# A change to a kernel

A Trainium2 kernel in raw Bass. Each change is traced through the code before it is run; then its result is given, and at the end why.

## The inputs

From the reference program:

~~~python
kernel_name = 'mk_gnn_ffn_d2_gnn_r32_0a91ad'
~~~

The reference program's inputs, by name, type and shape:

~~~text
x: float32 [3125, 256]
src: int32 [50000]
dst: int32 [50000]
edge_type_16: int32 [50000]
L0_gnn_W_self: float32 [3, 256, 256]
L0_gnn_W_neigh: float32 [3, 256, 256]
L0_gnn_bias: float32 [3, 256]
L0_ffn_gamma: float32 [256]
L0_ffn_beta: float32 [256]
L0_ffn_Wr: float32 [256, 8]
L0_ffn_br: float32 [8]
L0_ffn_W1: float32 [8, 256, 512]
L0_ffn_b1: float32 [8, 512]
L0_ffn_W2: float32 [8, 512, 256]
L0_ffn_b2: float32 [8, 256]
L1_gnn_relvectors: float32 [16, 256]
L1_gnn_w_ih: float32 [768, 256]
L1_gnn_w_hh: float32 [768, 256]
L1_gnn_b_ih: float32 [768]
L1_gnn_b_hh: float32 [768]
L1_ffn_gate_w: float32 [256, 16]
L1_ffn_gate_b: float32 [16]
L1_ffn_w1: float32 [16, 256, 512]
L1_ffn_b1: float32 [16, 512]
L1_ffn_w2: float32 [16, 512, 256]
L1_ffn_b2: float32 [16, 256]
L1_ffn_gamma: float32 [256]
L1_ffn_beta: float32 [256]
~~~

## The kernel

This version passes the check below. Parts that the changes do not touch are left out, as marked.

~~~python
from contextlib import ExitStack
import numpy as np
import concourse.bass as bass
from concourse import mybir
F32 = mybir.dt.float32
F16 = mybir.dt.float16
I32 = mybir.dt.int32
ALU = mybir.AluOpType
ACT = mybir.ActivationFunctionType
AX = mybir.AxisListType
P = 128
N_NODES = 3125
D = 256
KD = D // P
N_EDGES = 50000
N_REL = 16
NT = -(-N_NODES // P)
NP = NT * P
LAST = N_NODES - (NT - 1) * P
REL_ROW = -(-LAST // 32) * 32
EROWS = 80
ECOLS = N_EDGES // EROWS
BLOCK = 125
KB = ECOLS // BLOCK
NBLOCK = N_EDGES // BLOCK
WIN = 5
NWIN = 640
WG = NWIN // P
SUB = 4
BANKS = 3
WSTEP = SUB * BANKS
# ... lines 32 to 42 left out
LO_SCALE = 2048.0
BANK = 512
# ... lines 45 to 52 left out
def max_tiles(experts):
    return 2 * NP // P + experts
# ... lines 55 to 62 left out
        def sem(name):
            self.held.append(self.nc.alloc_semaphore(tag + name))
            return self.held[-1]
# ... lines 66 to 69 left out
    first = max(1, -(-behind // n))
# ... lines 71 to 80 left out
def early(t):
    return isinstance(t, int) and t < 0
def rows(t):
    return bass.ds(t * P, P)
def used_rows(t, whole=False):
    return slice(0, REL_ROW) if isinstance(t, int) and t == NT - 1 and not whole else slice(0, P)
def tile_of(a, t):
    return a[:, bass.ds(t, 1), :].rearrange("p a d -> p (a d)")
def uses(b, n=2):
    return (NT - b + n - 1) // n
# ... lines 91 to 94 left out
def build_counts(nc, ins, cst, dr):
    with ExitStack() as ctx:
        sb = lambda n, s, d=F32: ctx.enter_context(nc.sbuf_tensor(n, s, d))
        sem = cst.semaphores.stage("graph_")
        pb = lambda n: ctx.enter_context(nc.psum_tensor(n, [P, BANK], F32))
# ... lines 100 to 102 left out
        at = 6 * ECOLS
# ... lines 104 to 111 left out
        base = sb("base", [P, NWIN])
# ... lines 113 to 115 left out
        first = sb("first", [EROWS, KB])
        block_no, block_i = sb("block_no", [P, WG]), sb("block_i", [P, WG], I32)
        inside, begin, begin_i = sb("inside", [P, WG]), sb("begin", [P, WG]), sb("begin_i", [P, WG], I32)
        key_row, key_place, key_rel, key_node = (sb(f"key_{n}", [P, NWIN], F16) for n in ("row", "place", "rel", "node"))
# ... lines 120 to 125 left out
        zeros = sb("zeros", [P, D])
# ... lines 127 to 132 left out
        ps = [pb(f"ps_counts{i}") for i in range(2 * BANKS)]
# ... lines 134 to 137 left out
        consts, slow_consts, zeroed, filled = sem("consts"), sem("slow_consts"), sem("zeroed"), sem("filled")
# ... lines 139 to 162 left out
        with nc.Block() as block:
            @block.sync
            def _(sp):
                sp.dma_start(raw[:, 1], ins["dst"].rearrange("(p e) -> p e", p=EROWS)).then_inc(dst_loaded, 16)
                sp.dma_start(raw[:, 0], ins["src"].rearrange("(p e) -> p e", p=EROWS)).then_inc(edge_loaded, 16)
# ... lines 168 to 172 left out
                load_layer(sp, ins, cst, 0)
                for g in range(WG):
# ... lines 175 to 181 stand in the diff
                    out, pattern, base=base, channel_multiplier=step, allow_small_or_imprecise_dtypes=True)
                nc.gpsimd.memset(tail[:], TAG + (NOWHERE << 16)).then_inc(padded, 1)
                iota(base[:], [[WIN, NWIN]])
# ... lines 185 to 504 left out
        sb = lambda n, s, d=F32: ctx.enter_context(nc.sbuf_tensor(tag + n, s, d))
        sem = cst.semaphores.stage(tag)
        weights, bias, w_loaded = cst.layer_weights, cst.layer_bias, cst.layer_loaded
        w_count = 16 * LAYER_LOADS * (layer + 1)
        B = 4
        h = cst.layer_rows[0:B]
        hn = [sb(f"hn{b}", [P, D])[:] for b in range(2)] if norm else h
# ... lines 512 to 514 left out
        small = [sb(f"small{b}", [P, 10]) for b in range(2)]
# ... lines 516 to 519 left out
        stored = [sem(f"stored{b}") for b in range(2)]
        var_ready, std_ready, normed = sem("var_ready"), sem("std_ready"), sem("normed")
# ... lines 522 to 632 left out
def aggregate(nc, ins, cst, dr, tag, parts, target, relu=False, residual=None, mixture=None,
              next_layer=None):
    with ExitStack() as ctx:
        sb = lambda n, s, d=F32: ctx.enter_context(nc.sbuf_tensor(tag + n, s, d))
        pair = lambda n, s, d=F32: [sb(f"{n}{b}", s, d) for b in range(2)]
        bank = lambda n, s: [ctx.enter_context(nc.psum_tensor(tag + f"{n}{b}", s, F32)) for b in range(2)]
        sem = cst.semaphores.stage(tag)
        own, total, out = cst.layer_rows[0:2], pair("total", [P, D]), pair("out", [P, D])
        ps = bank("ps", [P, 2 * D])
        loaded = [sem(f"loaded{b}") for b in range(2)]
        stored = [sem(f"stored{b}") for b in range(2)]
        summed, taken, ready = sem("summed"), sem("taken"), sem("ready")
# ... lines 645 to 653 left out
            var_ready, std_ready = ([sem(f"{n}{i}") for i in range(2)] for n in ("var_ready", "std_ready"))
# ... lines 655 to 658 left out
        with nc.Block() as block:
            @block.sync
            def _(sp):
                def load(t, b):
                    sp.dma_start(own[b], dr.own[rows(t), :]).then_inc(loaded[b], 16)
                    if residual is not None:
# ... lines 665 to 671 stand in the diff
                    sp.dma_start(target[rows(t), :], out[b][:]).then_inc(stored[b], 16)
# ... lines 673 to 797 left out
def score_rows(nc, cst, dr, tag, x, stats, E, router, router_bias, tokens, logit, beta):
    with ExitStack() as ctx:
        sb = lambda n, s, d=F32: ctx.enter_context(nc.sbuf_tensor(tag + n, s, d))
        bank = lambda n, s: [ctx.enter_context(nc.psum_tensor(tag + f"{n}{b}", s, F32)) for b in range(2)]
        sem = cst.semaphores.stage(tag)
        weights, bias = sb("router", [P, KD, E]), sb("bias", [P, E])
        dev, inv = sb("dev", [P, NT]), sb("inv", [P, NT])
        B = 4
        xn = [sb(f"xn{b}", [P, D]) for b in range(B)]
# ... lines 807 to 809 left out
        w_loaded, std_ready, normed, kept, stored = sem("w_loaded"), sem("std_ready"), sem("normed"), sem("kept"), sem("stored")
# ... lines 811 to 813 left out
        with nc.Block() as block:
            @block.sync
            def _(sp):
                sp.dma_start(weights[:], router.rearrange("(k p) e -> p k e", p=P)).then_inc(w_loaded, 16)
                sp.dma_start(bias[:], router_bias.partition_broadcast(P)).then_inc(w_loaded, 16)
                sp.dma_start(shift[:], beta.partition_broadcast(P)).then_inc(shift_loaded, 16)
# ... lines 820 to 828 stand in the diff
                def score(u, b):
# ... lines 830 to 885 left out
def route(nc, cst, dr, tag, E, logit, plan, expert_weights):
    with ExitStack() as ctx:
        sb = lambda n, s, d=F32: ctx.enter_context(nc.sbuf_tensor(tag + n, s, d))
        sem = cst.semaphores.stage(tag)
        pb = lambda n, s: ctx.enter_context(nc.psum_tensor(tag + n, s, F32))
        MT = plan.token.shape[1]
        BITS = P.bit_length() - 1
        HALF = NP // 2
        expert_no = sb("expert_no", [P, NT, E])
        first_of = sb("first_of", [P, E, NT])
        top = [sb(f"top{c}", [P, NT]) for c in range(2)]
        least = sb("least", [P, NT])
        key = sb("key", [P, NT, E])
        chosen = sb("chosen", [P, 2, NT, E])
        either = sb("either", [P, NT, E])
        ratio = sb("ratio", [P, NT])
# ... lines 902 to 906 left out
        base = sb("base", [P, E])
# ... lines 908 to 911 left out
        number = sb("number", [P, P, NT], F16)
# ... lines 913 to 927 stand in the diff
                sp.dma_start(expert_weights.b1_rows[:], expert_weights.b1.rearrange("e (k p) -> (e k) p", p=P)).then_inc(
# ... lines 929 to 934 stand in the diff
                act.wait_ge(gap_ready, 1)
                nc.scalar.activation(ratio[:], ratio[:], ACT.Exp).then_inc(exp_ready, 1)
# ... lines 937 to 949 left out
            def _(dve):
                dve.wait_ge(consts, 1)
                wide = lambda a: a.unsqueeze(2).to_broadcast([P, NT, E])
                for c in range(2):
# ... lines 954 to 963 left out
                    if c == 0:
                        nc.vector.scalar_tensor_tensor(logit[:], chosen[:, c], -3e38, logit[:], ALU.mult, ALU.add)
                        dve.drain()
                nc.vector.tensor_tensor(either[:], chosen[:, 0], chosen[:, 1], ALU.add).then_inc(picked, 1)
# ... lines 968 to 973 stand in the diff
                dve.drain()
                nc.vector.tensor_scalar(tiles_i[:], upto[:, :, NT - 1], float(P - 1), None, ALU.add)
# ... lines 976 to 1010 left out
                for c in range(2):
                    nc.vector.tensor_tensor(at_place[c][:], number[:], to_all(slot_at[0][:, c], P), ALU.is_equal)
                    if c > 0:
                        dve.drain()
# ... lines 1015 to 1042 stand in the diff
                                                                         allow_small_or_imprecise_dtypes=True)
                iota(expert_no[:], [[0, NT], [1, E]], 0)
                nc.gpsimd.memset(ones[:], 1.0)
                nc.gpsimd.memset(first_of[:], 1.0)
# ... lines 1047 to 1054 stand in the diff
                        ap=plan.token[:, b:b + 1], axis=0)).then_inc(expert_weights.fetch_done[b], 16)
def open_experts(ctx, nc, cst, tag, experts, w1, w2, b1, buffers, shelf=()):
    weights = Weights()
    sb = lambda n, s: ctx.enter_context(nc.sbuf_tensor(tag + n, s, F32))
    sem = cst.semaphores.stage(tag)
    homes = list(shelf) + [sb(f"rows{b}", [P, KH * D])[:] for b in range(2 * buffers - len(shelf))]
# ... lines 1061 to 1067 stand in the diff
def load_expert(sp, weights, e, b):
    sp.dma_start(weights.up[b], weights.w1[bass.ds(e, 1)].rearrange("a (k p) h -> p (a k) h", p=P)).then_inc(
# ... lines 1070 to 1076 stand in the diff
        pb = lambda n, s: ctx.enter_context(nc.psum_tensor(tag + n, s, F32))
        E, B = weights.experts, weights.buffers
# ... lines 1079 to 1081 left out
        b2_all = sb("b2_all", [P, E, D])
        fetched, fetch_done = weights.fetched, weights.fetch_done
        x, x_ready = sb("x", [P, D]), sem("x_ready")
        index_ready, fetch_begun, fetch_ready = sem("index_ready"), sem("fetch_begun"), sem("fetch_ready")
        index, row = (sb(n, [P, 2], I32) for n in ("index", "row"))
# ... lines 1087 to 1098 stand in the diff
            _, (start, end) = nc.values_load_multi_w_load_instructions(
                plan.bounds[0:1, bass.ds(e, 1), :].rearrange("p e c -> p (e c)"), engines=[engine.engine],
# ... lines 1101 to 1106 left out
        with nc.Block(no_gpsimd_drain=True) as block:
# ... lines 1108 to 1118 left out
            def _(pool):
                total = pool.value_load(plan.bounds[0:1, E - 1, 1:2], min_val=1, max_val=most)
                pool.sem_inc(y_free, 2)
                def fetch(k, b):
# ... lines 1123 to 1126 left out
                    pool.sem_inc(fetch_begun, 1)
                    pool.indirect_dma_start(fetched[:, b, :], None, dr.tokens, bass.IndirectOffsetOnAxis(
                        ap=index[:, b:b + 1], axis=0)).then_inc(fetch_done[b], 16)
                def store(k, b):
                    first = isinstance(k, int) and k == 0 and b == 0
                    if not first:
                        pool.wait_ge(y_stored, k * 32 + b * 16)
                        pool.sem_inc(y_free, 1)
# ... lines 1135 to 1142 stand in the diff
                    fetch(1, b)
# ... lines 1144 to 1154 left out
            def _(pe):
# ... lines 1156 to 1163 left out
                def step(e, k, b, start, end):
                    with pe.Fori(start, end) as q:
                        pe.wait_ge(w_loaded[b], k * 32 + 32)
                        pe.wait_ge(xT_ready, q + 1)
                        for c in range(KH):
                            for i in range(KD):
                                last = nc.tensor.matmul(ps_h[c][:, 0:P], up[b][:, i, c * P:(c + 1) * P], xT[:, i, :],
# ... lines 1171 to 1177 stand in the diff
                            last = nc.tensor.matmul(ps_y[:, 0:D], hT[:, c, :], down[b][:, c, :],
# ... lines 1179 to 1182 left out
            def _(act):
# ... lines 1184 to 1187 left out
                def step(e, k, b, start, end):
                    with act.Fori(start, end) as q:
                        for c in range(KH):
                            act.wait_ge(h_ready, q * KH + (c + 1))
                            nc.scalar.activation(hT[:, c, :], ps_h[c][:, 0:P], function,
# ... lines 1193 to 1233 stand in the diff
        tag = "relate_"
        sb = lambda n, s, d=F32: ctx.enter_context(nc.sbuf_tensor(tag + n, s, d))
# ... lines 1236 to 1251 stand in the diff
        summed, red_ready = sem("summed"), sem("red_ready")
        loop = lambda engine, step: tile_loop(engine, step, n=B, ahead=2, behind=2)
        buffer = lambda k, b: (k * 2 + b // 2, b % 2)
# ... lines 1255 to 1261 left out
        with nc.Block() as block:
            @block.sync
# ... lines 1264 to 1294 stand in the diff
            def _(pool):
                nc.gpsimd.memset(parts[REL_ROW:P, NT - 1, :], 0.0).then_inc(cleared, 1)
# ... lines 1297 to 1322 left out
            def _(act):
# ... lines 1324 to 1348 left out
                nc.scalar.copy(parts[rels, NT - 1, 0:D], vectors[rels, :]).then_inc(v_hi_ready, 1)
                act.wait_ge(v_rest_ready, 1)
                nc.scalar.activation(parts[rels, NT - 1, D:2 * D], rest[0][rels, :], ACT.Copy,
# ... lines 1352 to 1361 stand in the diff
                    nc.vector.reciprocal(small[b][:, 9:10], small[b][:, 8:9]).then_inc(inverted, 1)
                def remain(u, b):
                    dve.wait_ge(hi_ready, u + 1)
                    if not early(u - 2):
                        dve.wait_ge(lo_ready, u - 1)
                    nc.vector.tensor_tensor(rest[b][:], hn[b][:], tile_of(parts, u)[:, 0:D], ALU.subtract).then_inc(rest_ready, 1)
                def step(k, b):
                    t = k * B + b
# ... lines 1370 to 1399 stand in the diff
                remain(NT - 1, d)
                dve.wait_ge(v_hi_ready, 1)
                dve.wait_ge(v_loaded, 16)
                nc.vector.tensor_tensor(rest[0][rels, :], vectors[rels, :], parts[rels, NT - 1, 0:D],
# ... lines 1404 to 1443 stand in the diff
                    if past(t + 1):
                        sp.dma_start(output[t * P:N_NODES, :], out[b % 2][0:LAST, :]).then_inc(stored[b % 2], 16)
                    else:
                        sp.dma_start(output[rows(t), :], out[b % 2][:]).then_inc(stored[b % 2], 16)
                for b in range(B):
                    load(b, b)
                    if b == 0:
                        sp.dma_start(scale[:], gamma.partition_broadcast(P)).then_inc(w_loaded, 16)
                tile_loop(sp, step, n=B, ahead=B, behind=2)
                for b in range(2):
                    sp.wait_ge(stored[b], 16 * uses(b))
            @block.scalar
            def _(act):
                nc.scalar.preload_act_table(ACT.Sqrt)
                def step(k, b):
                    act.wait_ge(var_ready, k * B + b + 1)
                    norm_root(nc, cst, small[b % 2]).then_inc(std_ready, 1)
# ... lines 1461 to 1468 stand in the diff
                    nc.vector.reciprocal(small[b][:, 9:10], small[b][:, 8:9]).then_inc(inverted, 1)
                def last_of(u, use, b):
                    if not early(u - 2):
                        dve.wait_ge(stored[b], use * 16)
                    nc.vector.scalar_tensor_tensor(out[b][:], normal[b][:], small[b][:, 9:10], tile_of(base, u), ALU.mult,
# ... lines 1474 to 1506 stand in the diff
    for i, n in enumerate(("L1_gnn_w_ih", "L1_gnn_w_hh")):
        sp.dma_start(w_rows[:, i], ins[n].rearrange("(g p) d -> p g d", p=P)).then_inc(cst.gru_rows_loaded, 16)
def gru(nc, ins, cst, dr, w_rows, sums, states, source, result, stats):
    G = 3 * D
    GC = G // P
    with ExitStack() as ctx:
        sb = lambda n, s, d=F32: ctx.enter_context(nc.sbuf_tensor("gru_" + n, s, d))
        sem = cst.semaphores.stage("gru_")
        pb = lambda n, s: ctx.enter_context(nc.psum_tensor("gru_" + n, s, F32))
        B = 4
# ... lines 1517 to 1520 left out
        before = [sb(f"before{b}", [P, D]) for b in range(B)]
# ... lines 1522 to 1528 left out
        taken = [sb(f"taken{b}", [P, D]) for b in range(2)]
# ... lines 1530 to 1545 left out
        with nc.Block() as block:
# ... lines 1547 to 1617 left out
            def _(dve):
# ... lines 1619 to 1624 left out
                def finish(t, d):
                    dve.wait_ge(new_ready, t + 1)
                    nc.vector.tensor_tensor(taken[d][:], taken[d][:], new[d][:], ALU.mult)
                    dve.drain()
                    out = result[:, bass.ds(t, 1), :].rearrange("p a d -> p (a d)")
                    nc.vector.tensor_tensor(out, taken[d][:], kept[d][:], ALU.add)
                    dve.drain()
                    nc.vector.bn_stats(partial[:], out)
                    dve.drain()
                    nc.vector.bn_aggr(moments[d][:], partial[:])
                    dve.drain()
                    nc.vector.tensor_copy(tile_of(stats, t), moments[d][:])
# ... lines 1637 to 1656 left out
                finish(NT - 1, (NT - 1) % 2)
# ... lines 1658 to 1668 stand in the diff
        cst.semaphores = Semaphores(nc)
        cst.ident, cst.ones, cst.before = sb("ident", [P, P]), sb("ones", [P, P]), sb("before", [P, P])
        cst.eps = sb("eps", [P, 1])
        w_rows = sb("gru_rows", [P, 2, 3 * KD, D])
        with ExitStack() as graph:
# ... lines 1674 to 1678 left out
            if True:
# ... lines 1680 to 1685 left out
                with nc.sbuf_tensor("parts", [P, NT, 2 * D], F16) as parts:
                    sources, targets = (dr.x0, dr.h1, dr.h2), (dr.h1, dr.h2, dr.x1)
                    for layer in range(LAYERS):
                        project(nc, ins, cst, dr, layer, sources[layer], parts)
                        last = layer == LAYERS - 1
                        aggregate(nc, ins, cst, dr, f"agg{layer}_", parts, targets[layer], relu=not last,
                                  residual=dr.x0 if last else None, next_layer=None if last else layer + 1,
                                  mixture=(E0, ins["L0_ffn_Wr"], ins["L0_ffn_br"], ins["L0_ffn_gamma"], ins["L0_ffn_beta"],
                                           logit0) if last else None)
# ... lines 1695 to 1703 stand in the diff
                cst.semaphores.clear()
                with ExitStack() as matrices:
                    weights = open_experts(matrices, nc, cst, "experts0_", E0, ins["L0_ffn_W1"], ins["L0_ffn_W2"],
                                           ins["L0_ffn_b1"], 2, shelf=[
# ... lines 1708 to 1720 stand in the diff
            logit1 = mix.enter_context(nc.sbuf_tensor("logit1", [P, NT, E1], F32))
            score_rows(nc, cst, dr, "score1_", x3, stats3, E1, ins["L1_ffn_gate_w"], ins["L1_ffn_gate_b"], tokens, logit1,
                       ins["L1_ffn_beta"])
# ... lines 1724 to 1731 stand in the diff
    from concourse import bacc
    from concourse.bass_utils import run_bass_kernel_spmd
    nc = bacc.Bacc("TRN2", target_bir_lowering=False, num_devices=1)
    arrays, ins = {}, {}
# ... lines 1736 to 1738 left out
        ins[name] = nc.dram_tensor(f"in_{name}", a.shape, mybir.dt.from_np(a.dtype), kind="ExternalInput").ap()
# ... lines 1740 to 1743 left out
~~~

## The check

Each version is built for the chip and then run in the instruction-level simulator with its race detector on. The run must end, and the outputs must be finite and agree with the reference within bounds. A version can fail by a data race, a semaphore race, a deadlock, NaN or inf, wrong values, a read of memory that it has not written, or a refusal by the build. The simulator fills memory that was never written with NaN and refuses most reads of bytes that still belong to an earlier tile. The race detector takes semaphore waits and drains, with what follows from them, as order. Queue order serves between TensorE's matmuls and transposes, except in the row-tile case below; on another engine it does not order a compute instruction's write after an earlier compute instruction's read, whatever the distance. It also counts as data races, when nothing orders them, two engines on one PSUM bank and 32-partition quadrant, reads included; two matmuls from different row tiles of one tiling mode into one bank and quadrant; and two Pool instructions in which different Q7 cores both read or both write the same 16 partitions, the cores being counted from each operand's start partition. A wait on an engine's compute instruction covers its earlier compute instructions. Most reads of SBUF or PSUM bytes last written under another tensor's name are refused, padding included.

## Change 1, to the kernel above

~~~diff
--- before.py
+++ after.py
@@ -175,7 +175,9 @@
                     sp.wait_ge(edges_loaded[g], 16)
                 sp.dma_start(dr.x0[0:N_NODES, :], ins["x"]).then_inc(filled, 16)
                 sp.dma_start(dr.x0[N_NODES:NP, :], zeros[0:NP - N_NODES, :]).then_inc(filled, 16)
-                sp.wait_ge(filled, 16 * 2)
+                for total in (dr.x1, dr.mixed):
+                    sp.dma_start(total[NP:NP + P, :], zeros[:]).then_inc(filled, 16)
+                sp.wait_ge(filled, 16 * 4)
             @block.gpsimd
             def _(pool):
                 iota = lambda out, pattern, base=0, step=0: nc.gpsimd.iota(
@@ -665,7 +667,7 @@
                         sp.dma_start(before[b], residual[rows(t), :]).then_inc(loaded[b], 16)
                 def store_tokens(u, b):
                     sp.wait_ge(normed, u + 1)
-                    sp.dma_start(dr.tokens[rows(u), :], xn[b][:]).then_inc(tokens_stored[b], 16)
+                    sp.dma_start(dr.tokens[rows(u), 0:D], xn[b][:]).then_inc(tokens_stored[b], 16)
                 def step(k, b):
                     t = k * 2 + b
                     sp.wait_ge(ready, t + 1)
@@ -820,9 +822,10 @@
                 def step(k, b):
                     t = k * B + b
                     sp.wait_ge(kept, t + 1)
-                    sp.dma_start(dr.tokens[rows(t), :], tile_of(tokens, t)).then_inc(stored, 16)
+                    sp.dma_start(dr.tokens[rows(t), 0:D], tile_of(tokens, t)).then_inc(stored, 16)
+                    sp.dma_start(dr.mixed[rows(t), :], tile_of(tokens, t)).then_inc(stored, 16)
                 loop(sp, step)
-                sp.wait_ge(stored, 16 * NT)
+                sp.wait_ge(stored, 32 * NT)
             @block.tensor
             def _(pe):
                 pe.wait_ge(w_loaded, 32)
@@ -913,15 +916,16 @@
         token_no, token_code = sb("token_no", [P, NT], F16), sb("token_code", [P, NT], F16)
         at_place = [sb(f"at_place{c}", [P, P, NT], F16) for c in range(2)]
         token_at = [sb("token_at0", [P, MT, NT], F16)[:], number[:, 0:MT, :]]
-        code, second, empty, free_row = (a[:].rearrange("p t e -> p (t e)")[:, i * MT:(i + 1) * MT]
-                                         for a in (key, expert_no) for i in range(2))
+        code, empty, free_row = (a[:].rearrange("p t e -> p (t e)")[:, i * MT:(i + 1) * MT]
+                                 for a, i in ((key, 0), (key, 1), (expert_no, 0)))
         spare_row = sb("spare_row", [P, 1])
         ps_rank, ps_sum = pb("ps_rank", [P, BANK]), pb("ps_sum", [P, BANK])
         ps_token = [pb(f"ps_token{c}", [P, BANK]) for c in range(2)]
         consts, numbered = sem("consts"), sem("numbered")
         gap_ready, exp_ready, picked, summed, ranked, placed, tokens_known = (
             sem("gap_ready"), sem("exp_ready"), sem("picked"), sem("summed"), sem("ranked"), sem("placed"), sem("tokens_known"))
-        token_ready = sem("token_ready")
+        token_ready, weights_ready, weights_stored = sem("token_ready"), sem("weights_ready"), sem("weights_stored")
+        weight = sb("weight", [P, NT, 2])
         with nc.Block(no_gpsimd_drain=True) as block:
             @block.sync
             def _(sp):
@@ -929,6 +933,8 @@
                     expert_weights.b1_loaded, 16)
                 for b in range(expert_weights.buffers):
                     load_expert(sp, expert_weights, b, b)
+                sp.wait_ge(weights_ready, 1)
+                sp.dma_start(dr.tokens[:, D:D + 2].rearrange("(t p) c -> p t c", p=P), weight[:]).then_inc(weights_stored, 16)
             @block.scalar
             def _(act):
                 nc.scalar.preload_act_table(ACT.Exp)
@@ -968,6 +974,12 @@
                 nc.vector.tensor_tensor(ratio[:], top[1][:], top[0][:], ALU.subtract).then_inc(gap_ready, 1)
                 dve.wait_ge(numbered, 1)
                 nc.vector.scalar_tensor_tensor(token_code[:], token_no[:], 0.0, token_no[:], ALU.is_ge, ALU.add)
+                dve.wait_ge(exp_ready, 1)
+                nc.vector.tensor_scalar(least[:], ratio[:], 1.0, None, ALU.add)
+                dve.drain()
+                nc.vector.reciprocal(weight[:, :, 0], least[:])
+                dve.drain()
+                nc.vector.tensor_tensor(weight[:, :, 1], weight[:, :, 0], ratio[:], ALU.mult).then_inc(weights_ready, 1)
                 dve.wait_ge(summed, 1)
                 nc.vector.tensor_tensor_scan(upto[:].rearrange("p e t -> p (e t)"), first_of[:].rearrange("p e t -> p (e t)"),
                                              ps_sum[:, 0:NT * E], 0.0, ALU.mult, ALU.add)
@@ -1015,28 +1027,21 @@
                     nc.vector.tensor_tensor(token_at[c], number[:, 0:MT, :], to_all(slot_at[1][:, c], MT), ALU.is_equal)
                     dve.drain()
                     nc.vector.tensor_tensor(token_at[c], token_at[c], to_all(token_code[:], MT), ALU.mult).then_inc(placed, 1)
-                dve.wait_ge(exp_ready, 1)
-                nc.vector.tensor_scalar(least[:], ratio[:], 1.0, None, ALU.add)
-                dve.drain()
-                nc.vector.reciprocal(plan.weight[0][:], least[:])
-                dve.drain()
-                nc.vector.tensor_tensor(plan.weight[1][:], plan.weight[0][:], ratio[:], ALU.mult)
                 dve.wait_ge(tokens_known, 1)
                 nc.vector.tensor_copy(code, ps_token[0][:, 0:MT])
                 dve.drain()
                 dve.wait_ge(tokens_known, 2)
                 nc.vector.tensor_tensor(code, ps_token[1][:, 0:MT], code, ALU.add)
-                nc.vector.tensor_scalar(second, ps_token[1][:, 0:MT], 0.0, float(NP), ALU.not_equal, ALU.mult)
+                nc.vector.tensor_scalar(plan.second[:], ps_token[1][:, 0:MT], 0.0, None, ALU.not_equal)
+                nc.vector.tensor_scalar(plan.first[:], ps_token[1][:, 0:MT], 0.0, None, ALU.is_equal)
                 dve.drain()
                 nc.vector.tensor_scalar(empty, code, 0.0, float(HALF), ALU.is_le, ALU.add)
                 nc.vector.tensor_scalar(free_row, code, 0.0, spare_row[:, 0:1], ALU.is_equal, ALU.mult)
                 dve.drain()
                 nc.vector.scalar_tensor_tensor(plan.token[:], code, -1.0, empty, ALU.add, ALU.add).then_inc(token_ready, 1)
-                nc.vector.tensor_tensor(second, second, free_row, ALU.add)
-                dve.drain()
-                nc.vector.tensor_tensor(code, code, empty, ALU.add)
-                dve.drain()
-                nc.vector.scalar_tensor_tensor(plan.row[:], code, -1.0, second, ALU.add, ALU.add)
+                nc.vector.tensor_tensor(free_row, free_row, empty, ALU.add)
+                dve.drain()
+                nc.vector.scalar_tensor_tensor(plan.row[:], code, -1.0, free_row, ALU.add, ALU.add)
             @block.gpsimd
             def _(pool):
                 iota = lambda out, pattern, step, base=0: nc.gpsimd.iota(out, pattern, base=base, channel_multiplier=step,
@@ -1047,8 +1052,9 @@
                 pool.drain()
                 nc.gpsimd.memset(first_of[:, :, 0:1], 0.0).then_inc(consts, 1)
                 iota(token_no[:], [[P, NT]], 1, -HALF)
-                iota(spare_row[:], [[0, 1]], 1, 2 * NP - HALF)
+                iota(spare_row[:], [[0, 1]], 1, NP - HALF)
                 iota(number[:], [[1, P], [0, NT]], 0).then_inc(numbered, 1)
+                pool.wait_ge(weights_stored, 16)
                 pool.wait_ge(token_ready, 1)
                 for b in range(2):
                     pool.indirect_dma_start(expert_weights.fetched[:, b, :], None, dr.tokens, bass.IndirectOffsetOnAxis(
@@ -1061,7 +1067,7 @@
     weights.up = [homes[2 * b].rearrange("p (k h) -> p k h", k=KD) for b in range(buffers)]
     weights.down = [homes[2 * b + 1].rearrange("p (k d) -> p k d", k=KH) for b in range(buffers)]
     weights.b1, weights.b1_rows, weights.b1_loaded = b1, sb("b1_rows", [experts * KH, P]), sem("b1_loaded")
-    weights.fetched, weights.fetch_done = sb("fetched", [P, 2, D]), [sem(f"fetch_done{b}") for b in range(2)]
+    weights.fetched, weights.fetch_done = sb("fetched", [P, 2, D + 2]), [sem(f"fetch_done{b}") for b in range(2)]
     weights.loaded = [sem(f"w_loaded{b}") for b in range(buffers)]
     weights.w1, weights.w2, weights.buffers, weights.experts = w1, w2, buffers, experts
     return weights
@@ -1070,7 +1076,7 @@
         weights.loaded[b], 16)
     sp.dma_start(weights.down[b], weights.w2[bass.ds(e, 1)].rearrange("a (k p) d -> p (a k) d", p=P)).then_inc(
         weights.loaded[b], 16)
-def run_experts(nc, cst, dr, tag, weights, b2, function, plan):
+def run_experts(nc, cst, dr, tag, weights, b2, function, plan, total_rows):
     with ExitStack() as ctx:
         sb = lambda n, s, d=F32: ctx.enter_context(nc.sbuf_tensor(tag + n, s, d))
         sem = cst.semaphores.stage(tag)
@@ -1087,12 +1093,13 @@
         xT = sb("xT", [P, KD, P])
         hT = sb("hT", [P, KH, P])
         y = sb("y", [P, 2, D])
+        part, weight = sb("part", [P, 2]), sb("weight", [P, plan.token.shape[1]])
         ps_x, ps_y, ps_b = pb("ps_x", [P, KD, P]), pb("ps_y", [P, BANK]), pb("ps_b", [P, BANK])
         ps_h = [pb(f"ps_h{c}", [P, BANK]) for c in range(KH)]
         b1_turned, b2_loaded = sem("b1_turned"), sem("b2_loaded")
         x_turned, xT_ready = sem("x_turned"), sem("xT_ready")
         h_ready, hT_ready, y_product, y_ready = sem("h_ready"), sem("hT_ready"), sem("y_product"), sem("y_ready")
-        y_stored, y_free = sem("y_stored"), sem("y_free")
+        y_stored, y_free, y_taken = sem("y_stored"), sem("y_free"), sem("y_taken")
         row_ready, store_begun = sem("row_ready"), sem("store_begun")
         most = max_tiles(E)
         def bounds(engine, e):
@@ -1135,8 +1142,8 @@
                     pool.wait_ge(row_ready, k * 2 + (b + 1))
                     pool.wait_ge(y_ready, k * 2 + (b + 2))
                     pool.sem_inc(store_begun, 1)
-                    pool.indirect_dma_start(dr.chosen, bass.IndirectOffsetOnAxis(ap=row[:, b:b + 1], axis=0), y[:, b, :],
-                                            None).then_inc(y_stored, 16)
+                    pool.indirect_dma_start(total_rows, bass.IndirectOffsetOnAxis(ap=row[:, b:b + 1], axis=0), y[:, b, :],
+                                            None, compute_op=ALU.add).then_inc(y_stored, 16)
                 for b in range(2):
                     fetch(0, b)
                 for b in range(2):
@@ -1171,7 +1178,7 @@
                                                         start=i == 0, stop=i == KD - 1)
                             last.then_inc(h_ready, 1)
                         turn(q + 1)
-                        pe.wait_ge(y_ready, q + 1)
+                        pe.wait_ge(y_taken, q + 1)
                         for c in range(KH):
                             if c % 2 == 0:
                                 pe.wait_ge(hT_ready, q * KH + (c + 2))
@@ -1193,41 +1200,53 @@
                                                  bias=b1_col[:, bass.ds(e * KH + c, 1)]).then_inc(hT_ready, 1)
                         act.wait_ge(fetch_ready, q + 3)
                         act.wait_ge(x_turned, q + 2)
-                        nc.scalar.copy(x[:], fetched[:, bass.ds(q % 2, 1), :].rearrange("p a d -> p (a d)")).then_inc(
+                        nc.scalar.copy(x[:], fetched[:, bass.ds(q % 2, 1), 0:D].rearrange("p a d -> p (a d)")).then_inc(
                             x_ready, 1)
                 expert_loop(act, step)
             @block.vector
             def _(dve):
                 dve.sem_inc(y_ready, 1)
-                nc.vector.tensor_copy(index[:], plan.token[:, 2:4]).then_inc(index_ready, 2)
+                dve.sem_inc(y_taken, 1)
+                def weigh(q, b):
+                    pair = fetched[:, bass.ds(b, 1), D:D + 2].rearrange("p a d -> p (a d)")
+                    nc.vector.tensor_tensor(part[:, 0:1], pair[:, 1:2], plan.second[:, bass.ds(q, 1)], ALU.mult)
+                    dve.drain()
+                    return nc.vector.scalar_tensor_tensor(weight[:, bass.ds(q, 1)], pair[:, 0:1], plan.first[:, bass.ds(q, 1)],
+                                                          part[:, 0:1], ALU.mult, ALU.add)
+                nc.vector.tensor_copy(index[:], plan.token[:, 2:4])
                 dve.wait_ge(fetch_ready, 1)
-                nc.vector.tensor_copy(x[:], fetched[:, 0, :]).then_inc(x_ready, 1)
+                weigh(0, 0).then_inc(index_ready, 1)
+                nc.vector.tensor_copy(x[:], fetched[:, 0, 0:D]).then_inc(x_ready, 1)
                 dve.wait_ge(x_turned, 1)
                 nc.vector.tensor_copy(xT[:], ps_x[:]).then_inc(xT_ready, 1)
                 dve.wait_ge(fetch_ready, 2)
-                nc.vector.tensor_copy(x[:], fetched[:, 1, :]).then_inc(x_ready, 1)
+                nc.vector.tensor_copy(x[:], fetched[:, 1, 0:D]).then_inc(x_ready, 1)
+                weigh(1, 1).then_inc(index_ready, 1)
                 dve.wait_ge(b2_loaded, 16)
                 def step(e, k, b, start, end):
                     with dve.Fori(start, end) as q:
                         dve.wait_ge(x_turned, q + 2)
                         nc.vector.tensor_copy(xT[:], ps_x[:]).then_inc(xT_ready, 1)
                         dve.wait_ge(fetch_ready, q + 3)
-                        nc.vector.tensor_copy(index[:, bass.ds(q % 2, 1)], plan.token[:, bass.ds(q + 4, 1)]).then_inc(index_ready, 1)
+                        nc.vector.tensor_copy(index[:, bass.ds(q % 2, 1)], plan.token[:, bass.ds(q + 4, 1)])
+                        weigh(q + 2, q % 2).then_inc(index_ready, 1)
                         dve.wait_ge(y_product, q + 1)
                         dve.wait_ge(y_free, q + 1)
                         nc.vector.tensor_copy(row[:, bass.ds(q % 2, 1)], plan.row[:, bass.ds(q, 1)]).then_inc(row_ready, 1)
-                        nc.vector.tensor_tensor(y[:, bass.ds(q % 2, 1), :].rearrange("p a d -> p (a d)"), ps_y[:, 0:D],
-                                                b2_all[:, bass.ds(e, 1), :].rearrange("p a d -> p (a d)"),
-                                                ALU.add).then_inc(y_ready, 1)
+                        mine = y[:, bass.ds(q % 2, 1), :].rearrange("p a d -> p (a d)")
+                        nc.vector.tensor_tensor(mine, ps_y[:, 0:D], b2_all[:, bass.ds(e, 1), :].rearrange("p a d -> p (a d)"),
+                                                ALU.add).then_inc(y_taken, 1)
+                        dve.drain()
+                        nc.vector.tensor_scalar(mine, mine, weight[:, bass.ds(q, 1)], None, ALU.mult).then_inc(y_ready, 1)
                 expert_loop(dve, step)
                 total = dve.value_load(plan.bounds[0:1, E - 1, 1:2], min_val=1, max_val=most)
                 dve.wait_ge(store_begun, total + 0)
-                dve.sem_inc(row_ready, 1)
+                nc.vector.tensor_copy(row[:, bass.ds(total % 2, 1)], plan.row[:, bass.ds(total, 1)]).then_inc(row_ready, 1)
                 dve.sem_inc(y_ready, 1)
                 dve.wait_ge(fetch_begun, total + 2)
                 dve.sem_inc(index_ready, 1)
                 dve.sem_inc(x_ready, 1)
-def relate(nc, ins, cst, dr, plan, parts, w_rows):
+def relate(nc, ins, cst, dr, parts, w_rows):
     rels = slice(REL_ROW, REL_ROW + N_REL)
     HEAD = 8
     with ExitStack() as ctx:
@@ -1236,16 +1255,14 @@
         pair = lambda n, s, d=F32: [sb(f"{n}{b}", s, d) for b in range(2)]
         sem = cst.semaphores.stage(tag)
         B = 4
-        y = [[w_rows[:, c, b, :] for c in range(2)] for b in range(B)]
-        x = [w_rows[:, b // 2, B + b % 2, :] for b in range(B)]
-        mixed, out, small = pair("mixed", [P, D]), pair("out", [P, D]), pair("small", [P, 10])
+        x = [w_rows[:, 0, b, :] for b in range(B)]
+        total, red, small = pair("total", [P, D]), pair("red", [P, D]), pair("small", [P, 10])
         hn, rest = pair("hn", [P, D]), pair("rest", [P, D])
         vectors = sb("vectors", [P, D])
         ps = [ctx.enter_context(nc.psum_tensor(tag + f"ps{b}", [P, 2 * D], F32)) for b in range(HEAD)]
         got = [sem(f"got{b}") for b in range(B)]
-        stored, hn_stored, red_stored = ([sem(f"{n}{b}") for b in range(2)] for n in ("stored", "hn_stored", "red_stored"))
-        var_ready, std_ready, begun, taken, inverted = (sem("var_ready"), sem("std_ready"), sem("begun"), sem("taken"),
-                                                        sem("inverted"))
+        hn_stored, red_stored = ([sem(f"{n}{b}") for b in range(2)] for n in ("hn_stored", "red_stored"))
+        var_ready, std_ready, inverted = sem("var_ready"), sem("std_ready"), sem("inverted")
         normed, hi_ready, rest_ready, lo_ready = sem("normed"), sem("hi_ready"), sem("rest_ready"), sem("lo_ready")
         v_loaded, cleared, v_hi_ready, v_rest_ready, rels_ready = (sem("v_loaded"), sem("cleared"), sem("v_hi_ready"),
                                                                    sem("v_rest_ready"), sem("rels_ready"))
@@ -1264,31 +1281,24 @@
             def _(sp):
                 def load(t, b):
                     sp.dma_start(x[b], dr.x1[rows(t), :]).then_inc(got[b], 16)
-                    for c in range(2):
-                        sp.dma_start(y[b][c], dr.chosen[bass.ds(c * NP + t * P, P), :]).then_inc(got[b], 16)
                 def store_normed(u, b):
                     sp.wait_ge(normed, u + 1)
                     sp.dma_start(dr.hn[rows(u), :], hn[b % 2][:]).then_inc(hn_stored[b % 2], 16)
                 def step(k, b):
                     t = k * B + b
-                    sp.wait_ge(taken, t + 1)
+                    store_normed(t, b)
                     if not past(t + B):
                         load(t + B, b)
-                    sp.dma_start(dr.x2[rows(t), :], out[b % 2][:]).then_inc(stored[b % 2], 16)
-                    if not early(t - 1):
-                        store_normed(t - 1, b + 1)
                 def store_sums(t, k, b, bank):
                     sp.wait_ge(red_ready, t + 1)
-                    sp.dma_start(dr.red[rows(t), :], out[b][:]).then_inc(red_stored[b], 16)
+                    sp.dma_start(dr.red[rows(t), :], red[b][:]).then_inc(red_stored[b], 16)
                 for b in range(B):
                     load(b, b)
                 sp.dma_start(vectors[rels, :], ins["L1_gnn_relvectors"]).then_inc(v_loaded, 16)
                 tile_loop(sp, step, n=B, ahead=B, behind=2)
-                store_normed(NT - 1, NT - 1)
                 load_gru_rows(sp, ins, cst, w_rows)
                 sums_loop(sp, store_sums)
                 for b in range(2):
-                    sp.wait_ge(stored[b], 16 * uses(b))
                     sp.wait_ge(hn_stored[b], 16 * uses(b))
                     sp.wait_ge(red_stored[b], 16 * uses(b))
             @block.gpsimd
@@ -1352,10 +1362,10 @@
                                      scale=LO_SCALE).then_inc(rels_ready, 1)
             @block.vector
             def _(dve):
-                def norm_of(u, use, b):
+                def norm_of(u, use, b, at):
                     if not early(u - 2):
                         dve.wait_ge(hn_stored[b], use * 16)
-                    nc.vector.tensor_scalar(hn[b][:], out[b][:], small[b][:, 6:7], small[b][:, 9:10], ALU.subtract,
+                    nc.vector.tensor_scalar(hn[b][:], x[at], small[b][:, 6:7], small[b][:, 9:10], ALU.subtract,
                                             ALU.mult).then_inc(normed, 1)
                 def inverse_of(u, b):
                     dve.wait_ge(std_ready, u + 1)
@@ -1370,30 +1380,22 @@
                     use, d = buffer(k, b)
                     behind = not early(t - 1)
                     before_use, before_d = buffer(k, b - 1) if b > 0 else buffer(k - 1, B - 1)
-                    dve.wait_ge(got[b], k * 48 + 48)
-                    nc.vector.scalar_tensor_tensor(mixed[d][:], y[b][0], plan.weight[0][:, bass.ds(t, 1)], x[b],
-                                                   ALU.mult, ALU.add).then_inc(begun, 1)
+                    dve.wait_ge(got[b], k * 16 + 16)
+                    nc.vector.bn_stats(small[d][:, 0:6], x[b])
                     if behind:
                         inverse_of(t - 1, before_d)
                     if not early(t - 2):
-                        dve.wait_ge(stored[d], use * 16)
-                    dve.wait_ge(begun, t + 1)
-                    nc.vector.scalar_tensor_tensor(out[d][:], y[b][1], plan.weight[1][:, bass.ds(t, 1)], mixed[d][:],
-                                                   ALU.mult, ALU.add).then_inc(taken, 1)
+                        remain(t - 2, d)
                     if behind:
                         dve.wait_ge(inverted, t)
-                        norm_of(t - 1, before_use, before_d)
-                    dve.wait_ge(taken, t + 1)
-                    nc.vector.bn_stats(small[d][:, 0:6], out[d][:])
-                    if not early(t - 2):
-                        remain(t - 2, d)
+                        norm_of(t - 1, before_use, before_d, b - 1)
                     dve.drain()
                     nc.vector.bn_aggr(small[d][:, 6:8], small[d][:, 0:6]).then_inc(var_ready, 1)
                 loop(dve, step)
                 u, use, d = NT - 1, (NT - 1) // 2, (NT - 1) % 2
                 inverse_of(u, d)
                 dve.drain()
-                norm_of(u, use, d)
+                norm_of(u, use, d, (NT - 1) % B)
                 remain(NT - 2, 1 - d)
                 dve.drain()
                 dve.wait_ge(cleared, 1)
@@ -1404,40 +1406,37 @@
                                         ALU.subtract).then_inc(v_rest_ready, 1)
                 def keep_sums(t, k, b, bank):
                     dve.wait_ge(summed, t + 1)
-                    if early(t - 2):
-                        dve.wait_ge(stored[b], 16 * uses(b))
-                    else:
+                    if not early(t - 2):
                         dve.wait_ge(red_stored[b], k * 16)
-                    nc.vector.tensor_copy(mixed[b][:], ps[bank][:, 0:D])
-                    dve.drain()
-                    nc.vector.scalar_tensor_tensor(out[b][:], ps[bank][:, D:2 * D], 1.0 / LO_SCALE, mixed[b][:], ALU.mult,
+                    nc.vector.tensor_copy(total[b][:], ps[bank][:, 0:D])
+                    dve.drain()
+                    nc.vector.scalar_tensor_tensor(red[b][:], ps[bank][:, D:2 * D], 1.0 / LO_SCALE, total[b][:], ALU.mult,
                                                    ALU.add).then_inc(red_ready, 1)
                 dve.drain()
                 sums_loop(dve, keep_sums)
-def combine(nc, cst, dr, tag, plan, tokens, base, gamma, output):
+def finish(nc, cst, dr, tag, base, gamma, output):
     with ExitStack() as ctx:
         sb = lambda n, s, d=F32: ctx.enter_context(nc.sbuf_tensor(tag + n, s, d))
         pair = lambda n, s, d=F32: [sb(f"{n}{b}", s, d) for b in range(2)]
         sem = cst.semaphores.stage(tag)
         B = 4
-        y = [[sb(f"y{b}_{c}", [P, D]) for c in range(2)] for b in range(B)]
-        mixed, out, small = pair("mixed", [P, D]), pair("out", [P, D]), pair("small", [P, 10])
+        mixed = [sb(f"mixed{b}", [P, D]) for b in range(B)]
+        out, small = pair("out", [P, D]), pair("small", [P, 10])
         normal, scale, w_loaded = pair("normal", [P, D]), sb("gamma", [P, D]), sem("w_loaded")
         got = [sem(f"got{b}") for b in range(B)]
         stored = [sem(f"stored{b}") for b in range(2)]
-        var_ready, std_ready, taken = sem("var_ready"), sem("std_ready"), sem("taken")
-        begun, inverted, centred, ready = sem("begun"), sem("inverted"), sem("centred"), sem("ready")
+        var_ready, std_ready = sem("var_ready"), sem("std_ready")
+        inverted, centred, ready = sem("inverted"), sem("centred"), sem("ready")
         loop = lambda engine, step: tile_loop(engine, step, n=B, ahead=2, behind=2)
         buffer = lambda k, b: (k * 2 + b // 2, b % 2)
         with nc.Block() as block:
             @block.sync
             def _(sp):
                 def load(t, b):
-                    for c in range(2):
-                        sp.dma_start(y[b][c][:], dr.chosen[bass.ds(c * NP + t * P, P), :]).then_inc(got[b], 16)
+                    sp.dma_start(mixed[b][:], dr.mixed[rows(t), :]).then_inc(got[b], 16)
                 def step(k, b):
                     t = k * B + b
-                    sp.wait_ge(taken, t + 1)
+                    sp.wait_ge(centred, t + 1)
                     if not past(t + B):
                         load(t + B, b)
                     sp.wait_ge(ready, t + 1)
@@ -1461,8 +1460,8 @@
                 loop(act, step)
             @block.vector
             def _(dve):
-                def norm_of(u, b):
-                    nc.vector.scalar_tensor_tensor(normal[b][:], mixed[b][:], small[b][:, 6:7], scale[:], ALU.subtract,
+                def norm_of(u, b, at):
+                    nc.vector.scalar_tensor_tensor(normal[b][:], mixed[at][:], small[b][:, 6:7], scale[:], ALU.subtract,
                                                    ALU.mult).then_inc(centred, 1)
                 def inverse_of(u, b):
                     dve.wait_ge(std_ready, u + 1)
@@ -1474,33 +1473,25 @@
                                                    ALU.add).then_inc(ready, 1)
                 def step(k, b):
                     t = k * B + b
-                    use, d = buffer(k, b)
+                    d = b % 2
                     behind = not early(t - 1)
                     before_use, before_d = buffer(k, b - 1) if b > 0 else buffer(k - 1, B - 1)
-                    dve.wait_ge(got[b], k * 32 + 32)
-                    nc.vector.scalar_tensor_tensor(mixed[d][:], y[b][0][:], plan.weight[0][:, bass.ds(t, 1)],
-                                                   tile_of(tokens, t), ALU.mult, ALU.add).then_inc(begun, 1)
+                    dve.wait_ge(got[b], k * 16 + 16)
+                    nc.vector.bn_stats(small[d][:, 0:6], mixed[b][:])
                     if behind:
                         if early(t - 2):
                             dve.wait_ge(w_loaded, 16)
                         inverse_of(t - 1, before_d)
-                        norm_of(t - 1, before_d)
-                    dve.wait_ge(begun, t + 1)
-                    nc.vector.scalar_tensor_tensor(mixed[d][:], y[b][1][:], plan.weight[1][:, bass.ds(t, 1)], mixed[d][:],
-                                                   ALU.mult, ALU.add).then_inc(taken, 1)
+                        norm_of(t - 1, before_d, b - 1)
+                    dve.drain()
+                    nc.vector.bn_aggr(small[d][:, 6:8], small[d][:, 0:6]).then_inc(var_ready, 1)
                     if behind:
-                        dve.wait_ge(inverted, t)
-                        dve.wait_ge(centred, t)
                         last_of(t - 1, before_use, before_d)
-                    dve.wait_ge(taken, t + 1)
-                    nc.vector.bn_stats(small[d][:, 0:6], mixed[d][:])
-                    dve.drain()
-                    nc.vector.bn_aggr(small[d][:, 6:8], small[d][:, 0:6]).then_inc(var_ready, 1)
                 loop(dve, step)
                 u, use, d = NT - 1, (NT - 1) // 2, (NT - 1) % 2
                 inverse_of(u, d)
                 dve.drain()
-                norm_of(u, d)
+                norm_of(u, d, (NT - 1) % B)
                 dve.drain()
                 last_of(u, use, d)
 def load_gru_rows(sp, ins, cst, w_rows):
@@ -1658,11 +1649,11 @@
 def four_blocks(nc, ins, out):
     scratch = lambda n, r, c=D: nc.dram_tensor(n, [r, c], F32, kind="Internal").ap()
     dr = Scratch()
-    dr.x0, dr.x1, dr.x2 = (scratch(f"x{i}", NP) for i in range(3))
+    dr.x0, dr.x1, dr.mixed = scratch("x0", NP), scratch("x1", NP + P), scratch("mixed", NP + P)
     dr.h1, dr.h2 = scratch("h1", NP), scratch("h2", NP)
     dr.own, dr.hn, dr.red = scratch("own", NP), scratch("hn", NP), scratch("red", NP)
     dr.packed = nc.dram_tensor("packed", [N_EDGES + 2 * P, 1], I32, kind="Internal").ap()
-    dr.tokens, dr.chosen = scratch("tokens", NP), scratch("chosen", 2 * NP + P)
+    dr.tokens = scratch("tokens", NP, D + 2)
     with ExitStack() as ctx:
         sb = lambda n, s, d=F32: ctx.enter_context(nc.sbuf_tensor(n, s, d))
         cst = Resident()
@@ -1695,9 +1686,9 @@
             def plan_for(stack, tag, experts):
                 pb = lambda n, s, d=F32: stack.enter_context(nc.sbuf_tensor(tag + n, s, d))
                 plan = Plan()
-                plan.weight = [pb(f"weight{c}", [P, NT]) for c in range(2)]
                 plan.bounds = pb("bounds", [1, experts, 2], I32)
                 plan.token, plan.row = (pb(n, [P, max_tiles(experts) + 6], I32) for n in ("token", "row"))
+                plan.first, plan.second = (pb(n, [P, max_tiles(experts) + 6]) for n in ("first", "second"))
                 return plan
             with ExitStack() as mix:
                 plan = plan_for(mix, "mix0_", E0)
@@ -1708,13 +1699,13 @@
                                                w_rows[:].rearrange("p i c d -> p (i c d)")[:, i * KH * D:(i + 1) * KH * D]
                                                for i in range(3)])
                     route(nc, cst, dr, "route0_", E0, logit0, plan, weights)
-                    run_experts(nc, cst, dr, "experts0_", weights, ins["L0_ffn_b2"], ACT.Gelu, plan)
+                    run_experts(nc, cst, dr, "experts0_", weights, ins["L0_ffn_b2"], ACT.Gelu, plan, dr.x1)
                 cst.gru_rows_loaded = cst.semaphores.stage("gru_rows_")("loaded")
                 with nc.sbuf_tensor("parts_rel", [P, NT, 2 * D], F16) as parts:
-                    relate(nc, ins, cst, dr, plan, parts, w_rows)
+                    relate(nc, ins, cst, dr, parts, w_rows)
         E1 = ins["L1_ffn_gate_w"].shape[1]
         x3, stats3 = sb("x3", [P, NT, D]), sb("x3_stats", [P, NT, 2])
-        gru(nc, ins, cst, dr, w_rows, dr.red, dr.hn, dr.x2, x3, stats3)
+        gru(nc, ins, cst, dr, w_rows, dr.red, dr.hn, dr.x1, x3, stats3)
         with ExitStack() as mix:
             plan = plan_for(mix, "mix1_", E1)
             tokens = mix.enter_context(nc.sbuf_tensor("tokens1", [P, NT, D], F32))
@@ -1724,8 +1715,8 @@
             cst.semaphores.clear()
             weights = open_experts(mix, nc, cst, "experts1_", E1, ins["L1_ffn_w1"], ins["L1_ffn_w2"], ins["L1_ffn_b1"], 4)
             route(nc, cst, dr, "route1_", E1, logit1, plan, weights)
-            run_experts(nc, cst, dr, "experts1_", weights, ins["L1_ffn_b2"], ACT.Relu, plan)
-            combine(nc, cst, dr, "combine1_", plan, tokens=tokens, base=x3, gamma=ins["L1_ffn_gamma"], output=out)
+            run_experts(nc, cst, dr, "experts1_", weights, ins["L1_ffn_b2"], ACT.Relu, plan, dr.mixed)
+            finish(nc, cst, dr, "finish_", base=x3, gamma=ins["L1_ffn_gamma"], output=out)
         cst.semaphores.clear()
 _OUTPUT = "blocks_out"
 def kernel(**inputs):
~~~

### Trace

1. Inventory, in diff order.
 - `build_counts`: zero rows NP..NP+P of `dr.x1` and `dr.mixed`, `filled` to 64.
 - `aggregate`, `score_rows`: tokens into columns 0:D; `dr.mixed` stored too; `stored` to 32*NT.
 - `route`: aliases `code`, `empty`, `free_row`; new `weight`, `weights_ready`, `weights_stored`; weight arithmetic earlier; `plan.first`/`second`; spare rows at NP.
 - `open_experts`: `fetched` rows of D+2.
 - `run_experts`: `part`, `weight`, `y_taken`, `weigh`, accumulating scatter, real `row` copy at the end.
 - `relate`: no mixing, `x` straight into the norm.
 - `finish` replaces `combine`: `mixed` ring of 4.
 - `four_blocks`: scratch shapes, plan fields, arguments.

2. Row numbers. NT = 25, NP = 3200, HALF = 1600. For an empty slot code = 0, `empty` = 1601, `free_row` = p + 1600. The sum gives -1 + 1601 + p + 1600 = 3200 + p, inside NP+P = 3328 rows and distinct per partition. Token 0 has code -1600 and `empty` 1601, giving 0; token 1600 has code 1 and `empty` 1600, giving 1600. The arithmetic is right. `code` is no longer overwritten, and the `free_row` update is drained before `plan.row` reads it.

3. Do two accumulates to one row overlap? A token has two experts, so neighbouring tiles can share it. The Trainium skill's DMA page says nothing holds the bytes between an accumulate's read and write. Store q runs `pool.wait_ge(y_stored, k * 32 + b * 16)`, that is q*16, before it is issued: 16 for q=1, 160 for q=10. All earlier stores have landed. Within a tile the rows are distinct. Closed by that wait.

4. The extra store for an odd `total`. Replaying old rows would now add twice. `plan.row[:, bass.ds(total, 1)]` is an unused tile's column, so rows 3200+p. Is its slot still being read? `store_begun` at `total` means store total-1 has passed `y_stored` ≥ 16*(total-1), so store total-2 is complete. The slot is free, and `y` there holds finite old data.

5. Weights in `route`. `least` is rewritten after `exp_ready`, which follows `gap_ready` from VectorE and so covers earlier VectorE work. Whether left-out lines still use `least` afterwards is not printed. The two drains order the reciprocal and the product; SP waits `weights_ready`; Pool waits `weights_stored` 16 before the first gathers. Token t*128+p matches `weight[p, t]`. No cycle: ScalarE needs only `gap_ready`.

6. `y_taken`. It starts at 1 and reaches q+2 after step q; PE at q waits q+1, so PE rewrites `ps_y` at q=1 only after step 0 has read it. `y_ready` follows the in-place multiply, with a drain between. `y_free` still protects the slot: q=2 needs 3, posted after store 0 landed.

7. `fetched` reuse. `index_ready` is now posted by `weigh`: 1 after tile 0, 2 after tile 1, q+3 after step q. The gather waits themselves are left out, but the closing `fetch_begun` wait of `total + 2`, met with 2 + total posts, fits gather n needing n+1. The gather into slot q % 2 for tile q+4 then follows the reads of tile q+2. Whether left-out lines post `fetch_ready` without `index_ready` is not shown; the old prologue also needed `fetch_ready` before posting `x_ready`.

8. `part`. It is `[P, 2]`, yet every `weigh` writes and reads `part[:, 0:1]`. Is each read finished before the next write? Within a call the drain covers write then read. Across calls, the rewrite follows an earlier read on VectorE, and queue order does not count.
 - `weigh(0, 0)` to `weigh(1, 1)`: the `x` copy after `weigh(0, 0)` posts `x_ready`; PE turns it; VectorE waits `x_turned` 1. That covers the first read.
 - Steady state: `weigh(q + 2, ...)` in step q is followed by that step's drain, before the next step. Covered.
 - `weigh(1, 1)` to `weigh(2, 0)` in step 0: the last instruction of `weigh(1, 1)` reads `part`. Then come `b2_loaded` 16 (a DMA), `x_turned` 2, the `xT` copy, `fetch_ready` 3, the `index` copy, and the write of `part`.

9. Testing each of those waits. `x_turned` 2 rests on `x_ready` 2, posted by the `x` copy of slot 1, which stands before `weigh(1, 1)`, so it covers only earlier instructions. `fetch_ready` 3 is tile 2's gather; it rests on `index_ready` 1, posted by `weigh(0, 0)`, and on an early `x_ready`. Neither needs `index_ready` 2. `b2_loaded` says nothing about VectorE. The only drain inside `weigh(1, 1)` is before its reading instruction, and the next is in `weigh(2, 0)` after the write. The loop head lines are partly left out; the printed bounds loads show no drain. The read of `part[:, 0:1]` and its overwrite stay unordered, in both expert stages.

10. `finish`. Drains stand in every step between the reads and rewrites of `small` and `normal`; the dropped `inverted` wait is replaced by the drain before `bn_aggr`, after which `last_of` runs. `centred` t+1 guards the reload of `mixed[b]`, and `mixed[-1]` is buffer 3. `w_loaded` is still awaited in the first trailing step.

11. `relate`. `remain(t - 2, d)` moved ahead of `norm_of(t - 1)`; it reads `hn[d]`, while the norm writes the other slot, and that step's drain precedes the reuse of `hn[d]`. `hi_ready` t-1 needs only the norm of the previous step. `normed` t+1 guards the reload of `x[b]`. These changes hold.

12. Forecast. Indexing, accumulate order and ring reuse hold. The one certain gap is the prologue's write of `part` in step 0 after the read in `weigh(1, 1)`, with no drain or wait covering it, on every run with a first tile. A data race is expected, unless an unseen loop-head line drains VectorE.

Verdict before the run: it fails with a data race (chance of passing: 17 in 100).

### Result

The version passed the check. It also gave the right result on a Trainium2 chip.

## Why change 1 passed

A near version failed with a data race:

~~~text
RaceCondition: Single-core race (core 0)
READ(finish_small0) without proper synchronization with prior op WRITE(finish_small0) which is DVE instruction #2624, but this READ is only synchronized with DVE instructions through #2623.
Prior Instruction I-10847 : DVE BNStatsAggregate out=[dt.float32@finish_small0_set+6:[[10, 128], [1, 2]]] in=[dt.float32@finish_small0_set:[[10, 128], [1, 6]]]  update:S[finish_var_ready]++1
[cut]
~~~

From that version to this one:

~~~diff
--- before.py
+++ after.py
@@ -1482,6 +1482,6 @@
                         if early(t - 2):
                             dve.wait_ge(w_loaded, 16)
+                        inverse_of(t - 1, before_d)
                         norm_of(t - 1, before_d, b - 1)
-                        inverse_of(t - 1, before_d)
                     dve.drain()
                     nc.vector.bn_aggr(small[d][:, 6:8], small[d][:, 0:6]).then_inc(var_ready, 1)
~~~

The place the near run pins is `finish`. In step t, `norm_of(t - 1, before_d, b - 1)` reads `small[b][:, 6:7]`, which the previous step's `bn_aggr` wrote. No drain stands between that `bn_aggr` and this read.

What keeps it right is that `inverse_of(t - 1, before_d)` stands first. It begins with `dve.wait_ge(std_ready, u + 1)`. ScalarE posts `std_ready` from `norm_root` only after `act.wait_ge(var_ready, k * B + b + 1)`, and `bn_aggr` posts `var_ready`. The wait therefore covers the write before `norm_of` issues.

The near version differs only in putting `norm_of` first. Its message names the write of `finish_small0` columns 6 and 7 by I-10847, `update:S[finish_var_ready]++1`, and a read synchronized only through #2623 when the writer is #2624. The reading instruction is not printed; it is likely `norm_of`. VectorE queue order alone is no cover: the Trainium skill's VectorE page reports stale same-engine reads without a semaphore. Whether the near version errs on a chip is not run.

The accumulating scatter is kept single by `pool.wait_ge(y_stored, k * 32 + b * 16)` before each store after the first.

The trace in hindsight. Step 9 went wrong: "Neither needs `index_ready` 2." It took `fetch_ready` 3 as resting only on tile 2's gather. The gather posts `fetch_done[b]`, so `fetch_ready` is a separate count, likely posted by Pool in its program order. Pool runs `for b in range(2): fetch(0, b)` before `fetch(1, b)`. Two gathers are already in flight from `route`, so `fetch_ready` 3 likely belongs to `fetch(1, 0)`, behind `fetch(0, 1)`. Step 7's own rule, gather n needing n+1, makes that call wait for `index_ready` 2, which `weigh(1, 1).then_inc(index_ready, 1)` posts after reading `part`. So the overwrite in step 0 is ordered, and step 12's "certain gap" falls.

Of the columns of `small` that `bn_aggr` writes, step 10 tested only the order "between the reads and rewrites". It never asked what puts `norm_of`'s read after `bn_aggr`'s write; the printed `std_ready` wait in `inverse_of` answers that.

To carry over. When a VectorE buffer is rewritten or read without a drain, follow each wait in between through the other engine's program order, including its earlier calls, and in a reordered software pipeline check which call carries the wait that covers the producer.
